# A change to a kernel

A Trainium2 kernel in raw Bass. Each change is traced through the code before it is run; then its result is given, and at the end why.

## The inputs

From the reference program:

~~~python
kernel_name = 'mk_flamingo_gated_d2_seqx_r8_975eb1'
~~~

The reference program's inputs, by name, type and shape:

~~~text
x: float32 [8, 128, 128]
ctx_1024: float32 [8, 128, 128]
g_xattn: float32 [2]
g_ffn: float32 [2]
L0_xattn_w_q: float32 [128, 128]
L0_xattn_b_q: float32 [128]
L0_xattn_w_k: float32 [128, 128]
L0_xattn_b_k: float32 [128]
L0_xattn_w_v: float32 [128, 128]
L0_xattn_b_v: float32 [128]
L0_xattn_w_o: float32 [128, 128]
L0_xattn_b_o: float32 [128]
L0_ffn_w_gate: float32 [512, 128]
L0_ffn_w_up: float32 [512, 128]
L0_ffn_w_down: float32 [128, 512]
L1_xattn_Wq: float32 [128, 128]
L1_xattn_bq: float32 [128]
L1_xattn_Wk: float32 [128, 128]
L1_xattn_bk: float32 [128]
L1_xattn_Wv: float32 [128, 128]
L1_xattn_bv: float32 [128]
L1_xattn_Wo: float32 [128, 128]
L1_xattn_bo: float32 [128]
L1_ffn_Wg: float32 [16, 128]
L1_ffn_We_gate: float32 [16, 64, 128]
L1_ffn_We_up: float32 [16, 64, 128]
L1_ffn_We_down: float32 [16, 128, 64]
L1_ffn_Ws_gate: float32 [256, 128]
L1_ffn_Ws_up: float32 [256, 128]
L1_ffn_Ws_down: float32 [128, 256]
L1_ffn_Wsg: float32 [1, 128]
~~~

## The kernel

This version passes the check below. Parts that the changes do not touch are left out, as marked.

~~~python
from contextlib import ExitStack
import numpy as np
import concourse.bass as bass
from concourse import mybir
F32 = mybir.dt.float32
BF16 = mybir.dt.bfloat16
ALU = mybir.AluOpType
ACT = mybir.ActivationFunctionType
AX = mybir.AxisListType
B, S, D = 8, 128, 128
H, DK = 16, 8
NB = 4
HG = H // NB
INNER = 512
KEYS = 8
HALF = 4
NE, HID, SHARED = 16, 64, 256
NR = NE + 1
NC = (NE * HID + SHARED) // 128
# ... lines 20 to 24 left out
A_WQ, A_WK, A_ID = 0, 128, 256
# ... lines 26 to 29 left out
L_WQ, L_WK, L_WV, L_WO, L_SEES, L_BO, L_BQ = (128 * k for k in range(7))
L_BK, L_BV = 896, 897
L_COLS = 898
def build(nc, x, ctxT, aw, fw, lw, sel, ew, out):
    es = ExitStack()
    with es:
# ... lines 36 to 47 left out
        bank = [Bank(i) for i in range(8)]
        x_all = sb("x_all", [128, B * D])
# ... lines 50 to 56 left out
        lws = sb("lws", [128, L_COLS])
        sels = sb("sels", [128, NC * 128], BF16)
        ews = sb("ews", [128, NC * 3 * 128 + NR])
        tg = sb("tg", [128, 4])
        stats = sb("stats", [128, B * 6])
        mv = sb("mv", [128, B * 2])
        ve = sb("ve", [128, B])
        mhalf = sb("mhalf", [128, B])
        rstd = sb("rstd", [128, B])
        ident = a[:, A_ID:A_ID + 128]
        vz = sb("vz", [128, B, NB, HG, 32])
        ob = sb("ob", [128, NB, 32])
        W = HALF * 128
        xn = sb("xn", [128, 2, W])
        xnT = sb("xnT", [128, 2, W])
        full = sb("full", [128, 4, W])
        rest1 = sb("rest1", [128, 4, W])
        qT = sb("qT", [128, B * S])
        kT = sb("kT", [128, B * S])
        km = sb("km", [128, B, HG, S])
        vraw = rest1[:, 0:2, :].rearrange("p u n -> p (u n)")
        raw3 = full[:, 0:2, 0:HALF * HALF * H].rearrange("p w (i t) -> p w i t", i=HALF)
        qm = sb("qm", [128, B, HG, S])
        mxs = sb("mxs", [128, 2, 2, 32], BF16)
        mT = sb("mT", [128, S], BF16)
        minus = sb("minus", [128, HG, S], BF16)
        pT = sb("pT", [128, NB, W])
        magic = sb("magic", [128, 2])
        gbo = sb("gbo", [128, D])
        gbo3 = sb("gbo3", [128, D])
        table = sb("table", [128, 2])
# ... lines 88 to 109 left out
        kb = sb("kb", [128, 2, W])
        vb = sb("vb", [128, 2, W])
        kq = sb("kq", [128, 2, W])
        vo = sb("vo", [128, 2, W])
        n3, nT3 = full[:, 0:2, :], full[:, 2:4, :]
# ... lines 115 to 120 left out
        n4 = sb("n4", [128, 2, W])
# ... lines 122 to 127 left out
        both = sb("both", [128, B, 1])
# ... lines 129 to 134 left out
        e_sil = full[:, 0:2, :]
        e_t = xnT
        e_h = rest1[:, 0:2, :]
        names = """ld_x0 ld_x1 ld_c0 ld_c1 ld_a1 ld_a2 ld_f ld_l ld_s ld_e stored idle_ok ident_ok const_ok gates_ok v_ok vz_zero ob_zero ob_ok minus_ok wT_zero
            ln_stats0 ln_stats1 ln_mv0 ln_mv1 ln_ve0 ln_ve1 ln_rstd0 ln_rstd1
# ... lines 140 to 144 left out
            k3s v3s n3r t3p t3s s3p m3r s3r p3r l3r r3r pn3r pt3p pt3s y3p x3r
            n4r t4p t4s lgp lgs r_top r_both r_two r_rest r_chosen r_le r_th r_wt r_split wTp wTs
            e_Gp e_gp e_up e_silr e_tr e_hr e_yp e_y2 e_res""".split()
        sm = {n: sem(n) for n in names}
# ... lines 149 to 152 left out
                           [list(flat.ap[0]), [HG * 32 + DK, NB], [32, HG], [1, DK]])
        J_K, J_X, J_Q, J_V = (0, 4), (1, 5), (2, 6), (3, 7)
        J_RAW, J_KQ, J_VO = 8, (10, 12), (11, 13)
        def group_max(p):
            return bank[2 * p][:, 0:2 * HG].rearrange("p (g v) -> p g v", g=2)
        def job_bank(m):
            if m >= J_KQ[0]:
                return bank[2 + m % 2]
            return bank[4 + m % 2]
        def tok(t, n, w=128):
            return t[:, bass.ts(n, w)]
        def spread_of(k):
            return (NC - 1) * (k // NC) + min(k % NC, NC - 2)
        XSTEPS = 3
        STEPS2 = 4
        @block.sync
        def _(sp):
            sp.dma_start(x_all[:, 0:W], x[:, 0:W]).then_inc(sm["ld_x0"], 16)
            sp.dma_start(a[:, 0:A_1], aw[:, 0:A_1]).then_inc(sm["ld_a1"], 16)
            sp.dma_start(x_all[:, W:2 * W], x[:, W:2 * W]).then_inc(sm["ld_x1"], 16)
# ... lines 173 to 175 left out
            for done, (first, last) in enumerate(((0, W), (W, W + W // 2), (W + W // 2, 2 * W))):
                sp.wait_ge(sm["e_res"], done + 1)
                sp.dma_start(out[:, first:last], x_all[:, first:last]).then_inc(sm["stored"], 16)
            sp.wait_ge(sm["stored"], 48)
        @block.gpsimd
        def _(pool):
# ... lines 182 to 192 left out
            def rstd_of(r, s):
                hs = slice(s * HALF, (s + 1) * HALF)
                pool.wait_ge(sm[f"ln_mv{s}"], HALF * (r + 1))
                nc.gpsimd.tensor_scalar(ve[:, hs], mv[:, :].rearrange("p (b t) -> p b t", t=2)[:, hs, 1], EPS, None,
                                        ALU.add).then_inc(sm[f"ln_ve{s}"], 1)
                pool.wait_ge(sm[f"ln_ve{s}"], r + 1)
                nc.gpsimd.tensor_tensor(rstd[:, hs], ve[:, hs], mhalf[:, hs], ALU.pow).then_inc(sm[f"ln_rstd{s}"], 1)
# ... lines 200 to 233 left out
            def own_tokens(w, s):
                product, done = ((kb, "k3s"), (vb, "v3s"))[w]
                pool.wait_ge(sm["ld_l"], 16)
                pool.wait_ge(sm["proj_out"], J_RAW + w + 1)
                seen = raw3[:, w, :, s * HALF * KEYS:(s + 1) * HALF * KEYS].rearrange("p i t -> p t i")
                nc.gpsimd.tensor_tensor(product[:, s, :].rearrange("p (t c i) -> p t c i", c=HALF, i=HALF),
                                        seen.unsqueeze(2).to_broadcast([128, HALF * KEYS, HALF, HALF]),
                                        lws[:, L_SEES:L_SEES + H].rearrange("p (c i) -> p c i", c=HALF).unsqueeze(1)
                                        .to_broadcast([128, HALF * KEYS, HALF, HALF]),
                                        ALU.mult).then_inc(sm[done], 1)
            def x_prepare(m):
                pool.wait_ge(sm["q_mv"], m + 1)
                nc.gpsimd.tensor_scalar(ve[:, m:m + 1], mv[:, 2 * m + 1:2 * m + 2], EPS, None,
                                        ALU.add).then_inc(sm["q_ve"], 1)
                pool.wait_ge(sm["q_ve"], m + 1)
                nc.gpsimd.tensor_tensor(rstd[:, m:m + 1], ve[:, m:m + 1], mhalf[:, m:m + 1],
                                        ALU.pow).then_inc(sm["q_rstd"], 1)
                pool.wait_ge(sm["q_rstd"], m + 1)
                nc.gpsimd.tensor_scalar(tok(f_xn, m), tok(x_all, m), mv[:, 2 * m:2 * m + 1], rstd[:, m:m + 1],
                                        ALU.subtract, ALU.mult).then_inc(sm["q_xn"], 1)
            def x_dequant(m):
                pool.wait_ge(sm["q_step"], XSTEPS * m + 2)
                pool.wait_ge(sm["w_clip"], 1)
                nc.gpsimd.tensor_scalar(f_deq[:, 0, m:m + 1], f_a[:, 1, m:m + 1], fclip[:, 0:1], 0.5,
                                        ALU.mult, ALU.mult).then_inc(sm["q_deq"], 1)
                pool.wait_ge(sm["q_deq"], 2 * m + 1)
                nc.gpsimd.tensor_scalar(f_deq[:, 1, m:m + 1], f_a[:, 1, m:m + 1], fclip[:, 1:2],
                                        f_deq[:, 0, m:m + 1], ALU.mult, ALU.mult).then_inc(sm["q_deq"], 1)
            def gated_up(m):
# ... lines 263 to 267 left out
                nc.gpsimd.tensor_tensor(f_p[:, u, :], f_sil[:, u, :], f_up_s[:, u, :], ALU.mult).then_inc(sm["f_pr"], 1)
            spread_values(0)
            for n in range(B):
                causal(n, 0)
                causal(n, 1)
                if n == 0:
# ... lines 274 to 289 stand in the diff
                    spread_values(1)
                elif n == 2:
# ... lines 292 to 313 stand in the diff
                last = nc.gpsimd.tensor_scalar(n3[:, 1, b * D:(b + 1) * D], tok(x_all, HALF + b),
                                               mv[:, 2 * (HALF + b):2 * (HALF + b) + 1], rstd[:, HALF + b:HALF + b + 1],
                                               ALU.subtract, ALU.mult)
            last.then_inc(sm["n3r"], 1)
            bias_into_x(1)
            rstd_of(2, 1)
        @block.scalar
        def _(act):
            act.dma_start(cT[:, 0:W], ctxT[:, 0:W]).then_inc(sm["ld_c0"], 16)
            act.dma_start(a[:, A_1:A_COLS], aw[:, A_1:A_COLS]).then_inc(sm["ld_a2"], 16)
            act.dma_start(cT[:, W:2 * W], ctxT[:, W:2 * W]).then_inc(sm["ld_c1"], 16)
            act.dma_start(lws[:, :], lw).then_inc(sm["ld_l"], 16)
            act.dma_start(sels[:, :], sel).then_inc(sm["ld_s"], 16)
            act.wait_ge(sm["ld_a1"], 16)
            nc.scalar.activation(tg[:, :], a[:, A_GX:A_GX + 4], ACT.Tanh).then_inc(sm["gates_ok"], 1)
# ... lines 329 to 345 left out
            def layer1_copy(w):
                proj_ready(J_RAW + w)
                act.wait_ge(sm["ld_l"], 16)
                nc.scalar.activation(raw3[:, w, :, :].rearrange("p i t -> p (i t)"),
# ... lines 350 to 352 left out
            def kq_copy(s):
                proj_ready(J_KQ[s])
                nc.scalar.activation(kq[:, s, :], job_bank(J_KQ[s])[:, :], ACT.Copy).then_inc(sm["proj_out"], 1)
            def vo_copy(s):
                proj_ready(J_VO[s])
                nc.scalar.activation(vo[:, s, :], job_bank(J_VO[s])[:, :], ACT.Copy).then_inc(sm["proj_out"], 1)
# ... lines 359 to 401 left out
            nc.scalar.activation(gbo[:, :], a[:, A_BO:A_BO + D], ACT.Copy, scale=tg[:, 0:1]).then_inc(sm["gbo_ok"], 1)
            act.wait_ge(sm["ld_l"], 16)
            nc.scalar.activation(gbo3[:, :], lws[:, L_BO:L_BO + D], ACT.Copy,
                                 scale=tg[:, 1:2]).then_inc(sm["gbo3_ok"], 1)
# ... lines 406 to 434 left out
            def hidden_scale(n):
                u = n % 2
                act.wait_ge(sm["f_hstep"], STEPS2 * n + 3)
                if n >= 2:
                    act.wait_ge(sm["f_hTp"], n - 1)
                nc.scalar.activation(f_ht[:, u, :], f_h[:, u, :], ACT.Identity,
                                     scale=f_ah[:, n, 2:3], bias=magic[:, 0:1]).then_inc(sm["f_htr"], 1)
            def hT_copy(n):
                u = n % 2
                act.wait_ge(sm["f_hTp"], n + 1)
                nc.scalar.activation(f_hqT[:, u, :], bank[4][:, :], ACT.Identity,
                                     bias=magic[:, 1:2]).then_inc(sm["f_hTs"], 1)
            def xT3_copy(s):
                act.wait_ge(sm["t3p"], s + 1)
                nc.scalar.activation(nT3[:, s, :], bank[6 + s][:, :], ACT.Copy).then_inc(sm["t3s"], 1)
            def exp3(s):
                act.wait_ge(sm["s3r"], s + 1)
                nc.scalar.activation(p3[:, s, :], s3[:, s, :], ACT.Exp, scale=SCALE).then_inc(sm["p3r"], 1)
            def pT3_copy(s):
                act.wait_ge(sm["pt3p"], s + 1)
                nc.scalar.activation(pT3[:, s, :], bank[7][:, :], ACT.Copy).then_inc(sm["pt3s"], 1)
# ... lines 456 to 471 left out
            def wT_copy(s):
                act.wait_ge(sm["wTp"], s + 1)
                act.wait_ge(sm["wT_zero"], 1)
                nc.scalar.activation(wT[0:3 * NR, s * W:(s + 1) * W], bank[6 + s][:, :].bitcast(BF16)[0:3 * NR, 0:W],
                                     ACT.Copy).then_inc(sm["wTs"], 1)
            for n in range(B):
# ... lines 478 to 498 left out
                if n >= 4:
                    hT_copy(n - 4)
# ... lines 501 to 505 left out
                elif n == 1:
# ... lines 507 to 509 left out
                elif n == 2:
# ... lines 511 to 514 left out
                elif n == 3:
# ... lines 516 to 520 left out
                if n == 3:
                    weights_scaled(2)
            exp(B - 1, 2)
            exp(B - 1, 3)
# ... lines 525 to 560 stand in the diff
                    act.wait_ge(sm["e_tr"], k - 1)
                nc.scalar.activation(e_sil[:, k % 2, :], bank[k % 2][:, :], ACT.Silu).then_inc(sm["e_silr"], 1)
                if k == 0:
                    xT3_copy(1)
                elif k == 1:
                    wT_copy(0)
                elif k == 2:
                    exp3(1)
                elif k == 4:
                    pT3_copy(1)
                elif k == 6:
                    xT4_copy(1)
                elif k == 7:
                    logits_copy(1)
                    shared_tanh(1)
                elif k == 8:
                    chosen_tanh(1)
                elif k == 9:
                    wT_copy(1)
        @block.vector
        def _(dve):
            V = nc.vector
            V.memset(idle[:, :], 1.0).then_inc(sm["idle_ok"], 1)
            def aggregate(r, s):
                dve.wait_ge(sm[f"ln_stats{s}"], HALF * (r + 1))
                for b in range(s * HALF, (s + 1) * HALF):
                    V.bn_aggr(mv[:, 2 * b:2 * b + 2], stats[:, 6 * b:6 * b + 6]).then_inc(sm[f"ln_mv{s}"], 1)
# ... lines 588 to 590 left out
            def normalize(dst, n):
                return V.tensor_scalar(dst, tok(x_all, n), mv[:, bass.ds(2 * n, 1)], rstd[:, bass.ds(n, 1)],
                                       ALU.subtract, ALU.mult)
            def input_stats(s):
                dve.wait_ge(sm[f"ld_x{s}"], 16)
                for b in range(s * HALF, (s + 1) * HALF):
                    V.bn_stats(stats[:, 6 * b:6 * b + 6], x_all[:, b * D:(b + 1) * D]).then_inc(sm[f"ln_stats{s}"], 1)
                aggregate(0, s)
            def normalize_half(s):
                wait_rstd(0, s)
                for b in range(HALF):
                    last = normalize(xn[:, s, b * D:(b + 1) * D], HALF * s + b)
                last.then_inc(sm["a_xn"], 1)
            def k_masked(s):
                dve.wait_ge(sm["proj_out"], J_K[s] + 1)
                dve.wait_ge(sm["ld_a1"], 16)
                for v in range(HG):
                    V.tensor_scalar(km[:, HALF * s:HALF * (s + 1), v, :],
                                    kT[:, s * W:(s + 1) * W].rearrange("p (b t) -> p b t", b=HALF),
                                    a[:, A_MK + v:A_MK + v + 1], None, ALU.mult).then_inc(sm["km_ok"], 1)
            def q_masked(s, v):
                dve.wait_ge(sm["proj_out"], J_Q[s] + 1)
                V.tensor_scalar(qm[:, HALF * s:HALF * (s + 1), v, :],
                                qT[:, s * W:(s + 1) * W].rearrange("p (b t) -> p b t", b=HALF),
                                a[:, A_MK + v:A_MK + v + 1], None, ALU.mult).then_inc(sm["qm_ok"], 1)
# ... lines 616 to 625 left out
            def weight_scales():
                dve.wait_ge(sm["w_sum"], 1)
                V.tensor_scalar(fmean[:, :], bank[4][:, 0:3], 1.0 / (INNER * D), None, ALU.mult).then_inc(sm["w_mean"], 1)
# ... lines 629 to 632 left out
                V.tensor_tensor(fdown[:, :], fclip[:, 2:3], tg[:, 2:3], ALU.mult).then_inc(sm["w_deq"], 1)
            def heads_out(n):
# ... lines 635 to 637 left out
                V.tensor_tensor(oT[:, :], bank[6 + n % 2][:, 0:S], rl[:, :], ALU.mult).then_inc(sm["a_on"], 1)
            def residual(n):
                dve.wait_ge(sm["a_y"], n + 1)
                V.scalar_tensor_tensor(tok(x_all, n), bank[6 + n % 2][:, 2 * S:3 * S], tg[:, 0:1], tok(x_all, n),
                                       ALU.mult, ALU.add).then_inc(sm["a_res"], 1)
            def layer_stats(n):
                dve.wait_ge(sm["a_res"], n + 1)
                V.bn_stats(tok(stats, n, 6), tok(x_all, n)).then_inc(sm["q_st"], 1)
                dve.wait_ge(sm["q_st"], n + 1)
                V.bn_aggr(mv[:, 2 * n:2 * n + 2], stats[:, 6 * n:6 * n + 6]).then_inc(sm["q_mv"], 1)
# ... lines 648 to 651 left out
            def split_max(n, p):
# ... lines 653 to 659 left out
                V.tensor_tensor(mxs[:, p, :, HG:2 * HG], group_max(p), mxs[:, p, :, 0:HG],
                                ALU.subtract).then_inc(sm["a_mid"], 1)
# ... lines 662 to 671 left out
            def hidden(m):
# ... lines 673 to 677 left out
                V.tensor_tensor(f_h[:, u, :], bank[5][:, :], f_p[:, u, :], ALU.mult).then_inc(sm["f_hr"], 1)
            def hidden_steps(m):
# ... lines 680 to 690 left out
                V.tensor_scalar(f_ah[:, m, 3:4], f_ah[:, m, 1:2], fdown[:, 0:1], None,
                                ALU.mult).then_inc(sm["f_hstep"], 1)
            def ffn_residual(m):
                dve.wait_ge(sm["f_yp"], m + 1)
                dve.wait_ge(sm["f_hstep"], STEPS2 * (m + 1))
                V.scalar_tensor_tensor(tok(x_all, m), bank[4][:, 0:D], f_ah[:, m, 3:4], tok(x_all, m),
                                       ALU.mult, ALU.add).then_inc(sm["f_res"], 1)
                dve.wait_ge(sm["f_res"], m + 1)
                V.bn_stats(tok(stats, m, 6), tok(x_all, m)).then_inc(sm[f"ln_stats{m // HALF}"], 1)
            for n in range(B):
# ... lines 701 to 713 left out
                elif n >= 4:
# ... lines 715 to 729 left out
                elif n == 1:
                    weights_clipped(0)
                elif n == 2:
                    q_masked(1, 0)
                    q_masked(1, 1)
                elif n == 3:
# ... lines 736 to 738 left out
            def layer1_normalize(r, dst, s, done):
                wait_rstd(r, s)
                for b in range(HALF):
                    last = normalize(dst[:, s, b * D:(b + 1) * D], HALF * s + b)
                last.then_inc(sm[done], 1)
            def softmax3_args(s):
                dve.wait_ge(sm["s3p"], s + 1)
                V.tensor_reduce(m3[:, s, :].rearrange("p (b h) -> p b h", h=H),
                                bank[7 * s][:, :].rearrange("p (b j h) -> p b h j", b=HALF, h=H), AX.X,
                                ALU.max).then_inc(sm["m3r"], 1)
                dve.wait_ge(sm["m3r"], s + 1)
                V.tensor_tensor(s3[:, s, :].rearrange("p (b j h) -> p b j h", b=HALF, h=H),
                                bank[7 * s][:, :].rearrange("p (b j h) -> p b j h", b=HALF, h=H),
                                m3[:, s, :].rearrange("p (b h) -> p b h", h=H).unsqueeze(2)
                                .to_broadcast([128, HALF, KEYS, H]), ALU.subtract).then_inc(sm["s3r"], 1)
            def softmax3_normalize(s):
                dve.wait_ge(sm["p3r"], s + 1)
                V.tensor_reduce(m3[:, s, :].rearrange("p (b h) -> p b h", h=H),
                                p3[:, s, :].rearrange("p (b j h) -> p b h j", b=HALF, h=H), AX.X,
                                ALU.add).then_inc(sm["l3r"], 1)
# ... lines 759 to 761 left out
                V.tensor_tensor(pn3[:, s, :].rearrange("p (b j h) -> p b j h", b=HALF, h=H),
                                p3[:, s, :].rearrange("p (b j h) -> p b j h", b=HALF, h=H),
                                l3[:, s, :].rearrange("p (b h) -> p b h", h=H).unsqueeze(2)
                                .to_broadcast([128, HALF, KEYS, H]), ALU.mult).then_inc(sm["pn3r"], 1)
            def residual3(s):
                dve.wait_ge(sm["y3p"], s + 1)
                dve.wait_ge(sm["x_bo3"], s + 1)
                xs = x_all[:, s * W:(s + 1) * W]
                V.scalar_tensor_tensor(xs, bank[7][:, :], tg[:, 1:2], xs, ALU.mult, ALU.add).then_inc(sm["x3r"], 1)
                dve.wait_ge(sm["x3r"], s + 1)
                for b in range(s * HALF, (s + 1) * HALF):
                    V.bn_stats(stats[:, 6 * b:6 * b + 6], x_all[:, b * D:(b + 1) * D]).then_inc(sm[f"ln_stats{s}"], 1)
                aggregate(2, s)
            def router_pick(s):
# ... lines 776 to 784 left out
                V.scalar_tensor_tensor(le[:, hs, :], lg[:, hs, 0:NE], 2.0, both[:, hs, :].to_broadcast([128, HALF, NE]),
                                       ALU.mult, ALU.subtract).then_inc(sm["r_le"], 1)
# ... lines 787 to 792 left out
            def router_weights(s):
# ... lines 794 to 797 left out
                V.scalar_tensor_tensor(wt[:, hs, :], th[:, hs, :], 1.0, chosen[:, hs, :],
                                       ALU.add, ALU.mult).then_inc(sm["r_wt"], 1)
# ... lines 800 to 802 left out
                V.tensor_tensor(wr1[:, hs, :], wt[:, hs, :], whi[:, hs, 0, :], ALU.subtract).then_inc(sm["r_split"], 1)
                dve.wait_ge(sm["r_split"], 4 * s + 2)
                V.tensor_copy(whi[:, hs, 1, :], wr1[:, hs, :]).then_inc(sm["r_split"], 1)
                dve.wait_ge(sm["r_split"], 4 * s + 3)
                V.tensor_tensor(whi[:, hs, 2, :], wr1[:, hs, :], whi[:, hs, 1, :],
                                ALU.subtract).then_inc(sm["r_split"], 1)
            dve.wait_ge(sm["ld_l"], 16)
# ... lines 810 to 838 stand in the diff
                    .then_inc(sm["e_res"], 1)
            def gate_times_up(k):
                u = k % 2
                dve.wait_ge(sm["e_silr"], k + 1)
                dve.wait_ge(sm["e_up"], k + 1)
                V.tensor_tensor(e_t[:, u, :], e_sil[:, u, :], bank[2 + u][:, :], ALU.mult).then_inc(sm["e_tr"], 1)
            for k in range(2 * NC):
                u = k % 2
                if k != 1:
                    gate_times_up(k)
                if k == 0:
                    gate_times_up(1)
                dve.wait_ge(sm["e_tr"], k + 1)
                dve.wait_ge(sm["e_Gp"], spread_of(k) + 1)
                if k >= 2:
                    dve.wait_ge(sm["e_yp"], k - 1)
                V.tensor_tensor(e_h[:, u, :], e_t[:, u, :], bank[4 + spread_of(k) % 2][:, :],
                                ALU.mult).then_inc(sm["e_hr"], 1)
                if k == 1:
                    softmax3_args(1)
                elif k == 2:
                    softmax3_normalize(1)
                elif k == 4:
                    residual3(1)
                elif k == 5:
                    layer1_normalize(2, n4, 1, "n4r")
                elif k == 7:
                    router_pick(1)
                elif k == 8:
                    router_weights(1)
                if k == NC:
                    dve.wait_ge(sm["e_yp"], NC)
                    moe_residual(0, 6, 0, W)
            dve.wait_ge(sm["e_y2"], 1)
            moe_residual(1, 7, 0, W // 2)
            dve.wait_ge(sm["e_yp"], 2 * NC)
            moe_residual(1, 6, W // 2, W)
        @block.tensor
        def _(pe):
            mm = nc.tensor.matmul
            def keep_busy(t, count):
                for _ in range(count):
                    mm(bank[t][:, 0:2 * S], idle[:, 0:128], idle[:, :], start=True, stop=True)
# ... lines 882 to 887 left out
            keep_busy(0, 28)
            pe.wait_ge(sm["ld_a1"], 16)
            def x_transposes(s):
                pe.wait_ge(sm["a_xn"], s + 1)
                job_bank_free(J_X[s])
                for b in range(HALF):
                    last = nc.tensor.transpose(job_bank(J_X[s])[:, b * S:(b + 1) * S], xn[:, s, b * D:(b + 1) * D], ident)
                last.then_inc(sm["proj"], 1)
# ... lines 896 to 907 left out
            def v_proj(s):
                pe.wait_ge(sm["ld_a2"], 16)
                job_bank_free(J_V[s])
                for b in range(HALF):
                    last = mm(job_bank(J_V[s])[:, b * D:(b + 1) * D],
                              cT[:, (HALF * s + b) * S:(HALF * s + b + 1) * S],
                              a[:, A_WV:A_WV + D], start=True, stop=True)
                last.then_inc(sm["proj"], 1)
            def weight_sums():
# ... lines 917 to 919 left out
                mm(bank[4][:, 0:3], ones_sq[:, :], fabs[:, :], start=True, stop=True).then_inc(sm["w_sum"], 1)
            def layer1_proj(w):
# ... lines 922 to 924 left out
                for i in range(HALF):
                    for c in range(HALF):
                        last = mm(job_bank(J_RAW + w)[strip(c), i * B * KEYS:(i + 1) * B * KEYS],
# ... lines 928 to 930 left out
                last.then_inc(sm["proj"], 1)
            def keys_times_queries(s):
                pe.wait_ge(sm["k3s"], s + 1)
                job_bank_free(J_KQ[s])
                mm(job_bank(J_KQ[s])[:, :], lws[:, L_WQ:L_WQ + D], kb[:, s, :],
                   start=True, stop=True).then_inc(sm["proj"], 1)
            def values_times_outputs(s):
                pe.wait_ge(sm["v3s"], s + 1)
                job_bank_free(J_VO[s])
                for b in range(HALF):
                    last = mm(job_bank(J_VO[s])[:, b * D:(b + 1) * D], vb[:, s, b * S:(b + 1) * S],
                              lws[:, L_WO:L_WO + D], start=True, stop=True)
                last.then_inc(sm["proj"], 1)
            def y_proj(n):
                pe.wait_ge(sm["a_on"], n + 1)
                mm(bank[6 + n % 2][:, 2 * S:3 * S], oT[:, :], a[:, A_WO:A_WO + D], start=True, stop=True).then_inc(sm["a_y"], 1)
# ... lines 947 to 972 left out
            def subtract_max(n, p):
                pe.wait_ge(sm["a_mTs"], 2 * n + p + 1)
                if n == 0 and p == 0:
                    pe.wait_ge(sm["minus_ok"], 1)
                for v in range(HG):
                    for j in (2 * p, 2 * p + 1):
                        last = mm(bank[j][:, v * S:(v + 1) * S], minus[strip(j), v, :], mT[strip(j), :],
                                  start=False, stop=True, skip_group_check=True)
                        if v == HG - 1:
                            last.then_inc(sm["a_T"], 1)
            def heads(n, p):
# ... lines 984 to 989 left out
                for j in (2 * p, 2 * p + 1):
# ... lines 991 to 994 left out
                    for g in range(HG):
                        last = mm(bank[6 + n % 2][strip(g), S:2 * S], ob[:, j, :], pT[:, j, g * S:(g + 1) * S],
                                  start=False, stop=(j == NB - 1), skip_group_check=True)
                    last.then_inc(sm["a_PV"], 1)
            def xq_transpose(m):
                pe.wait_ge(sm["q_xs"], m + 1)
                if m:
                    pe.wait_ge(sm["f_us"], m)
                else:
                    pe.wait_ge(sm["proj_out"], J_RAW + 2)
                if m >= 2:
                    pe.wait_ge(sm["f_res"], m - 1)
                nc.tensor.transpose(bank[4][:, 0:S], tok(f_t, m), ident).then_inc(sm["f_xqTp"], 1)
            def gate_up(m):
                pe.wait_ge(sm["f_xqTs"], m + 1)
                if m == 0:
                    pe.wait_ge(sm["w_q"], 2)
                else:
                    pe.wait_ge(sm["f_th"], m)
                    pe.wait_ge(sm["f_hr"], m)
                mm(bank[5][:, :], f_xqT[:, bass.ts(m, S)], fq[:, 0, :], start=True, stop=True).then_inc(sm["f_gp"], 1)
                mm(bank[4][:, :], f_xqT[:, bass.ts(m, S)], fq[:, 1, :], start=True, stop=True).then_inc(sm["f_up"], 1)
            def h_transposes(m):
                u = m % 2
                pe.wait_ge(sm["f_htr"], m + 1)
                pe.wait_ge(sm["f_us"], min(m + 2, B))
                if m:
                    pe.wait_ge(sm["f_res"], m)
                for c in range(4):
                    last = nc.tensor.transpose(bank[4][:, c * S:(c + 1) * S],
                                               f_ht[:, u, c * 128:(c + 1) * 128], ident)
                last.then_inc(sm["f_hTp"], 1)
            def down(m):
                u = m % 2
                pe.wait_ge(sm["f_hTs"], m + 1)
                if m == 0:
                    pe.wait_ge(sm["w_q"], 3)
                for c in range(4):
                    last = mm(bank[4][:, 0:D], f_hqT[:, u, c * S:(c + 1) * S], fq[:, 2, c * D:(c + 1) * D],
                              start=(c == 0), stop=(c == 3))
                last.then_inc(sm["f_yp"], 1)
            k_proj(0)
            keep_busy(0, 10)
            x_transposes(0)
            keep_busy(0, 4)
# ... lines 1040 to 1046 left out
            scores(0, 1)
            v_proj(0)
            max_rows(0, 0)
            transposed_scores(0, 0)
            subtract_max(0, 0)
# ... lines 1052 to 1070 stand in the diff
                elif n == 2:
                    layer1_proj(0)
                score_masks(n, 1)
                max_rows(n, 0)
# ... lines 1075 to 1099 stand in the diff
                return last
            def x3_transposes(s):
                pe.wait_ge(sm["n3r"], s + 1)
                each(s, lambda b, c: nc.tensor.transpose(bank[6 + s][:, c], n3[:, s, c], ident)).then_inc(sm["t3p"], 1)
            def scores3_bias(s):
                if s == 1:
                    pe.wait_ge(sm["t3s"], 2)
                mm(bank[7 * s][:, :], lws[:, L_BQ:L_BQ + 128], kb[:, s, :], start=True, stop=False)
            def scores3(s):
                pe.wait_ge(sm["t3s"], s + 1)
                each(s, lambda b, c: mm(bank[7 * s][:, c], nT3[:, s, c], kq[:, s, c],
                                        start=False, stop=(b == HALF - 1))).then_inc(sm["s3p"], 1)
            def p3_transposes(s):
                pe.wait_ge(sm["pn3r"], s + 1)
                each(s, lambda b, c: nc.tensor.transpose(bank[7][:, c], pn3[:, s, c], ident)).then_inc(sm["pt3p"], 1)
            def y3_proj(s):
                pe.wait_ge(sm["pt3s"], s + 1)
                each(s, lambda b, c: mm(bank[7][:, c], pT3[:, s, c], vo[:, s, c],
                                        start=True, stop=True)).then_inc(sm["y3p"], 1)
            def x4_transposes(s):
                pe.wait_ge(sm["n4r"], s + 1)
                pe.wait_ge(sm["x3r"], s + 1)
                each(s, lambda b, c: nc.tensor.transpose(bank[6 + s][:, c], n4[:, s, c], ident))\
                    .then_inc(sm["t4p"], 1)
            def logits(s):
                pe.wait_ge(sm["t4s"], s + 1)
                each(s, lambda b, c: mm(bank[6 + s][:, b * NR:(b + 1) * NR], nT4[:, s, c],
                                        ews[:, NC * 3 * 128:NC * 3 * 128 + NR],
                                        start=True, stop=True)).then_inc(sm["lgp"], 1)
            def w_transposes(s):
                pe.wait_ge(sm["r_split"], 4 * s + 4)
                pe.wait_ge(sm["lgs"], s + 1)
                each(s, lambda b, c: nc.tensor.transpose(
# ... lines 1133 to 1136 left out
            def hidden_proj(k):
                s, c, u = k // NC, k % NC, k % 2
                if k >= 2:
                    pe.wait_ge(sm["e_silr"], k - 1)
                mm(bank[u][:, :], expert(c)[0], nT4[:, s, :], start=True, stop=True).then_inc(sm["e_gp"], 1)
                if k >= 2:
                    pe.wait_ge(sm["e_tr"], k - 1)
                mm(bank[2 + u][:, :], expert(c)[1], nT4[:, s, :], start=True, stop=True).then_inc(sm["e_up"], 1)
            def spread_weights(k):
                s, c, m = k // NC, k % NC, spread_of(k)
                if c == NC - 1:
                    return
                pe.wait_ge(sm["wTs"], s + 1)
                if m >= 2:
                    pe.wait_ge(sm["e_hr"], max(j for j in range(k) if spread_of(j) == m - 2) + 1)
                mm(bank[4 + m % 2][:, :], sels[:, c * 128:(c + 1) * 128], wT[:, s * W:(s + 1) * W],
                   start=True, stop=True).then_inc(sm["e_Gp"], 1)
            def down_proj(k):
                s, c, u = k // NC, k % NC, k % 2
                pe.wait_ge(sm["e_hr"], k + 1)
                for b in range(HALF):
                    t = 7 if s == 1 and b < 2 else 6
                    if k == NC and b == 2:
                        pe.wait_ge(sm["e_res"], 1)
                    last = mm(bank[t][:, b * D:(b + 1) * D], e_h[:, u, b * S:(b + 1) * S], expert(c)[2],
                              start=(c == 0 and (b == 0 or s == 1 and b == 2)), stop=(c == NC - 1),
                              skip_group_check=True)
# ... lines 1164 to 1215 stand in the diff
                if 0 < k < 2 * NC - 2:
                    hidden_proj(k + 2)
                if k == 3:
                    p3_transposes(1)
                down_proj(k)
                if k == 3:
                    y3_proj(1)
                elif k == 5:
                    x4_transposes(1)
                elif k == 6:
                    logits(1)
                elif k == 8:
                    w_transposes(1)
def kernel(**inputs):
    import concourse.bacc as bacc
    import ml_dtypes
    from concourse.bass_utils import run_bass_kernel_spmd
    i = {k: np.asarray(v) for k, v in inputs.items()}
    f32 = np.float32
    def out_rows(w):
# ... lines 1236 to 1255 left out
    sees = (np.arange(D)[:, None] // DK == np.arange(S)[None, :] % H).astype(f32)
# ... lines 1257 to 1265 left out
    down = down_chunks(np.concatenate([i["L1_ffn_We_down"].transpose(1, 0, 2).reshape(D, NE * HID),
# ... lines 1267 to 1278 left out
~~~

## The check

Each version is built for the chip and then run in the instruction-level simulator with its race detector on. The run must end, and the outputs must be finite and agree with the reference within bounds. A version can fail by a data race, a semaphore race, a deadlock, NaN or inf, wrong values, a read of memory that it has not written, or a refusal by the build. The simulator fills memory that was never written with NaN and refuses most reads of bytes that still belong to an earlier tile.

## Change 1, to the kernel above

~~~diff
--- before.py
+++ after.py
@@ -274,16 +274,16 @@
                     bias_into_x0(0)
                 elif n == 1:
                     bias_into_x0(1)
-                elif n == B - 1:
-                    rstd_of(1, 0)
+                else:
+                    x_dequant(n - 2)
+                    if n == B - 1:
+                        rstd_of(1, 0)
                 causal(n, 2)
                 causal(n, 3)
                 if n >= 1:
                     x_prepare(n - 1)
                 if n >= 2:
                     gated_up(n - 2)
-                if n >= 1:
-                    x_dequant(n - 1)
                 if n == 0:
                     nc.gpsimd.memset(wT[:, :], 0.0).then_inc(sm["wT_zero"], 1)
                 elif n == 1:
@@ -292,22 +292,21 @@
                     own_tokens(0, 0)
                 elif n == 3:
                     own_tokens(1, 0)
-                elif n == 4:
-                    own_tokens(0, 1)
-                elif n == 5:
-                    own_tokens(1, 1)
             def bias_into_x(s):
                 pool.wait_ge(sm["gbo3_ok"], 1)
                 pool.wait_ge(sm["n3r"], s + 1)
                 xs = x_all[:, s * W:(s + 1) * W].rearrange("p (b d) -> p b d", d=D)
                 nc.gpsimd.tensor_tensor(xs, xs, gbo3[:, :].unsqueeze(1).to_broadcast([128, HALF, D]),
                                         ALU.add).then_inc(sm["x_bo3"], 1)
+            x_dequant(6)
+            own_tokens(0, 1)
             bias_into_x(0)
             x_prepare(7)
             gated_up(6)
+            own_tokens(1, 1)
             x_dequant(7)
+            rstd_of(2, 0)
             gated_up(7)
-            rstd_of(2, 0)
             rstd_of(1, 1)
             pool.wait_ge(sm["ln_rstd1"], 2)
             for b in range(HALF):
@@ -525,36 +524,36 @@
             gate_tanh(5)
             tanh_plus_one(5)
             up_copy(5)
+            kq_copy(0)
+            vo_copy(0)
             hidden_scale(4)
             hT_copy(4)
-            kq_copy(0)
-            vo_copy(0)
+            xT3_copy(0)
             x_scaled(6)
-            xT3_copy(0)
             xqT_copy(6)
             gate_tanh(6)
+            exp3(0)
             tanh_plus_one(6)
             up_copy(6)
+            pT3_copy(0)
             hidden_scale(5)
-            exp3(0)
             hT_copy(5)
             x_scaled(7)
             xqT_copy(7)
             kq_copy(1)
+            vo_copy(1)
             gate_tanh(7)
             tanh_plus_one(7)
             up_copy(7)
-            pT3_copy(0)
             hidden_scale(6)
             hT_copy(6)
-            vo_copy(1)
-            hidden_scale(7)
-            nc.scalar.activation(table[:, 0:1], tg[:, 0:1], ACT.Silu)
-            hT_copy(7)
             xT4_copy(0)
             logits_copy(0)
             shared_tanh(0)
             chosen_tanh(0)
+            hidden_scale(7)
+            nc.scalar.activation(table[:, 0:1], tg[:, 0:1], ACT.Silu)
+            hT_copy(7)
             for k in range(2 * NC):
                 act.wait_ge(sm["e_gp"], k + 1)
                 if k >= 2:
@@ -810,29 +809,29 @@
             residual(6)
             layer_stats(6)
             hidden_steps(4)
+            layer1_normalize(1, n3, 0, "n3r")
             hidden(5)
-            layer1_normalize(1, n3, 0, "n3r")
             heads_out(7)
+            softmax3_args(0)
             x_steps(6)
             ffn_residual(4)
             residual(7)
             layer_stats(7)
+            softmax3_normalize(0)
             hidden_steps(5)
-            softmax3_args(0)
             hidden(6)
             x_steps(7)
+            residual3(0)
             ffn_residual(5)
-            softmax3_normalize(0)
             hidden_steps(6)
+            layer1_normalize(2, n4, 0, "n4r")
             hidden(7)
-            residual3(0)
             ffn_residual(6)
             hidden_steps(7)
-            layer1_normalize(2, n4, 0, "n4r")
+            router_pick(0)
+            router_weights(0)
             ffn_residual(7)
             aggregate(1, 1)
-            router_pick(0)
-            router_weights(0)
             def moe_residual(s, t, first, last):
                 xs = x_all[:, s * W + first:s * W + last]
                 V.scalar_tensor_tensor(xs, bank[t][:, first:last], tg[:, 3:4], xs, ALU.mult, ALU.add)\
@@ -1052,19 +1051,19 @@
             k_proj(1)
             for n in range(1, B):
                 score_masks(n, 0)
-                if n >= 5:
-                    down(n - 5)
                 max_rows(n - 1, 1)
                 scores(n, 0)
                 transposed_scores(n - 1, 1)
+                if n >= 5:
+                    down(n - 5)
                 if n >= 2:
                     y_proj(n - 2)
+                subtract_max(n - 1, 1)
                 if n >= 3:
                     xq_transpose(n - 3)
-                subtract_max(n - 1, 1)
+                heads(n - 1, 0)
                 if n >= 3:
                     gate_up(n - 3)
-                heads(n - 1, 0)
                 if n == 1:
                     x_transposes(1)
                     weight_sums()
@@ -1075,25 +1074,26 @@
                 scores(n, 1)
                 transposed_scores(n, 0)
                 subtract_max(n, 0)
+                heads(n - 1, 1)
                 if n >= 4:
                     h_transposes(n - 4)
-                heads(n - 1, 1)
                 if n == 1:
                     q_proj(1)
                     v_proj(1)
                 elif n == 2:
                     layer1_proj(1)
-            down(3)
             max_rows(B - 1, 1)
             transposed_scores(B - 1, 1)
+            down(3)
             y_proj(B - 2)
+            subtract_max(B - 1, 1)
             xq_transpose(5)
-            subtract_max(B - 1, 1)
+            heads(B - 1, 0)
             gate_up(5)
-            heads(B - 1, 0)
+            keys_times_queries(0)
+            values_times_outputs(0)
+            heads(B - 1, 1)
             h_transposes(4)
-            heads(B - 1, 1)
-            down(4)
             def each(s, f):
                 for b in range(HALF):
                     last = f(b, slice(b * S, (b + 1) * S))
@@ -1164,52 +1164,48 @@
                     if k == 2 * NC - 1 and b == 1:
                         last.then_inc(sm["e_y2"], 1)
                 last.then_inc(sm["e_yp"], 1)
-            keys_times_queries(0)
-            values_times_outputs(0)
             scores3_bias(0)
+            x3_transposes(0)
+            keep_busy(1, 3)
+            down(4)
+            y_proj(B - 1)
+            scores3(0)
+            xq_transpose(6)
+            keep_busy(1, 6)
+            gate_up(6)
+            keep_busy(1, 14)
+            p3_transposes(0)
             keep_busy(1, 4)
-            x3_transposes(0)
-            y_proj(B - 1)
+            y3_proj(0)
+            h_transposes(5)
+            keep_busy(1, 5)
+            down(5)
+            keys_times_queries(1)
+            values_times_outputs(1)
+            xq_transpose(7)
             keep_busy(1, 4)
-            xq_transpose(6)
-            scores3(0)
-            gate_up(6)
+            gate_up(7)
+            keep_busy(1, 8)
+            h_transposes(6)
             keep_busy(1, 6)
-            h_transposes(5)
+            down(6)
             keep_busy(1, 6)
-            down(5)
-            xq_transpose(7)
-            keep_busy(1, 6)
-            keys_times_queries(1)
-            gate_up(7)
-            keep_busy(1, 4)
-            p3_transposes(0)
-            values_times_outputs(1)
-            h_transposes(6)
-            y3_proj(0)
-            keep_busy(1, 4)
-            down(6)
-            keep_busy(1, 8)
-            h_transposes(7)
-            keep_busy(1, 8)
-            down(7)
-            keep_busy(1, 10)
             x4_transposes(0)
             keep_busy(1, 5)
             pe.wait_ge(sm["ld_e"], 16)
             logits(0)
             pe.wait_ge(sm["proj_out"], J_VO[1] + 1)
             hidden_proj(0)
+            h_transposes(7)
             hidden_proj(1)
-            x3_transposes(1)
+            down(7)
             w_transposes(0)
             hidden_proj(2)
             pe.wait_ge(sm["ld_s"], 16)
             pe.wait_ge(sm["f_res"], B)
             spread_weights(0)
             spread_weights(1)
-            scores3_bias(1)
-            scores3(1)
+            x3_transposes(1)
             for k in range(2 * NC):
                 if 0 < k < 2 * NC - 1:
                     spread_weights(k + 1)
~~~

### Trace

1. Hunks in order.
- Pool loop: `x_dequant` moves one trip later, as `x_dequant(n - 2)`. `own_tokens(0, 1)` and `own_tokens(1, 1)` leave the loop for the tail (`kb`, `vb`, `k3s`, `v3s`).
- Pool tail: `x_dequant(6)` is added and `rstd_of(2, 0)` moves before `gated_up(7)` (`ln_mv0`, `ln_rstd0`).
- Scalar tail: the half-0 copies and `exp3(0)` move earlier; `vo_copy(1)` moves before `gate_tanh(7)`; `hidden_scale(7)` and `hT_copy(7)` move behind `chosen_tanh(0)`.
- Vector tail: the half-0 layer-3 calls move earlier among the `hidden` and `ffn_residual` calls.
- Tensor loop: `down`, `xq_transpose`, `gate_up` and `h_transposes` each move later within a trip (banks 4, 5).
- Tensor, after the loop: `keys_times_queries(0)` and `values_times_outputs(0)` move before `heads(B - 1, 1)` (banks 2, 3).
- Tensor tail: reordered, with new `keep_busy(1, ...)` counts. `scores3_bias(1)` and `scores3(1)` are removed and `x3_transposes(1)` moves to just before the `k` loop (bank 7; `s3p`, `t3p`).

2. Pool dequant indices. The branch is `else`, so n = 2 gives m = 0, n = 3 gives m = 1, and n = 7 gives m = 5. The tail supplies 6 and 7. Each m from 0 to 7 occurs once and in order, so `pool.wait_ge(sm["q_deq"], 2 * m + 1)` keeps its meaning. In trip n, `x_dequant(n - 2)` still precedes `gated_up(n - 2)`. The wait `q_step >= 3m + 2` rests on work for an earlier m than before, so it is not harder to meet.

3. Own tokens. The order of calls is (0,0), (1,0), (0,1), (1,1), so `k3s` and `v3s` each reach 2. On the Tensor queue `keys_times_queries(1)` waits `k3s >= 2` after `down(5)`. On Pool, (1,1) stands behind `gated_up(6)`, which needs the up half of `gate_up(6)` copied. `gate_up(6)` is issued before `values_times_outputs(1)`, so no cycle arises here.

4. Does `rstd_of(2, 0)` before `gated_up(7)` close a cycle? It waits `ln_mv0 >= 12`, from `aggregate(2, 0)` in `residual3(0)`. Vector runs `hidden(6)`, `x_steps(7)`, then `residual3(0)`. `hidden(6)` needs `gated_up(6)` and `x_steps(7)` needs `x_prepare(7)`, both earlier on Pool. `residual3(0)` needs `y3p >= 1` from `y3_proj(0)`, which stands before `h_transposes(5)`, and `x_bo3 >= 1` from `bias_into_x(0)`. `hidden(7)`, which needs `gated_up(7)`, follows `layer1_normalize(2, n4, 0, "n4r")`. This wait can be met.

5. The half-0 chain across Tensor, Scalar and Vector. `scores3(0)` waits `t3s >= 1`; Scalar reaches `xT3_copy(0)` after `hT_copy(4)`, which needs `h_transposes(4)`, issued earlier. Vector's `softmax3_args(0)` then gives `s3r`. `ffn_residual(4)` follows it, and `xq_transpose(6)` waits `f_res >= 5`; both `down(4)` and `scores3(0)` are ahead of that transpose. `p3_transposes(0)` waits `pn3r >= 1`, from `softmax3_normalize(0)` after `layer_stats(7)`, which depends on `y_proj(B - 1)`, already issued. Scalar's `pT3_copy(0)` follows `up_copy(6)`, whose `gate_up(6)` is issued before `p3_transposes(0)`. `xq_transpose(7)` waits `f_res >= 6`; `down(5)` and `y3_proj(0)` precede it. No stall is found.

6. The last FFN block. `h_transposes(7)` waits `f_htr >= 8`, given by `hidden_scale(7)`, now behind `xT4_copy(0)`, `logits_copy(0)` and the router tanh copies. Their feeders, `x4_transposes(0)` and `logits(0)`, are issued before `h_transposes(7)`, and `router_pick(0)` follows `hidden_steps(7)`, which needs `hidden(7)`. `down(7)` then permits `ffn_residual(7)`. That chain is ordered.

7. Banks 2 and 3. `job_bank(10)` is `bank[2 + 0]`, bank 2, and job 11 is bank 3. These are also the score banks of j = 2 and 3 for n = 7, read by `exp(B - 1, 2)` and `exp(B - 1, 3)`. `keys_times_queries(0)` waits `k3s >= 1`, met long before, and then calls `job_bank_free(J_KQ[0])`. Formerly `heads(B - 1, 1)` stood in front, and it consumes the `pT` which those exps write. The printed lines do not show what `job_bank_free` waits for; its body is left out. The exposure stays possible and is not established.

8. Half 1 of layer 3. What signals `s3p`? The only increment in the printed code is in `scores3`: `start=False, stop=(b == HALF - 1))).then_inc(sm["s3p"], 1)`, where `each` returns the last matmul, so one call adds 1. The old tail called `scores3(0)` and, after `spread_weights(1)`, `scores3_bias(1)` and `scores3(1)`: total 2. The new tail calls `scores3(0)` once. After `spread_weights(1)` it reads `x3_transposes(1)` and then `for k in range(2 * NC):`.

9. Could the half-1 calls stand inside the `k` loop? The old hunk covers lines 1164 to 1215, and its last line is `spread_weights(k + 1)`. The printed kernel resumes at once with `if 0 < k < 2 * NC - 2:`, then `hidden_proj(k + 2)`, `p3_transposes(1)` at k = 3, `down_proj(k)`, `y3_proj(1)` at k = 3, `x4_transposes(1)` at 5, `logits(1)` at 6 and `w_transposes(1)` at 8. None is `scores3(1)`, and no left-out range lies between. The final value of `s3p` is therefore 1.

10. Who waits for 2? The Vector loop at k = 1 calls `softmax3_args(1)`, whose first line is `dve.wait_ge(sm["s3p"], s + 1)`, that is, `s3p >= 2`. NC = (16*64 + 256) / 128 = 10, so the loop runs k = 0 to 19 and k = 1 is reached. Before it, k = 0 performs `gate_times_up(0)` and `gate_times_up(1)`, then the `e_hr` product; k = 1 performs its own product, and then the wait never ends.

11. Following the stop. Scalar at k = 2 calls `exp3(1)`, waiting `s3r >= 2`, which Vector would give only after that wait. Tensor at k = 2 needs `e_hr >= 3` in `down_proj(2)`, whose product is in Vector's k = 2 trip. Sync waits `e_res >= 1`, raised first by `moe_residual` at k = NC. All four stay blocked, whatever the timing.

12. Weighing. The missing `scores3(1)` is certain on every schedule: `s3p` ends at 1 against a wait for 2. The early write of banks 2 and 3 would be met sooner if `job_bank_free` did not cover the exps, but no printed line shows that, so it ranks second. The forecast is that the run stops with Vector held in `softmax3_args(1)`.

Verdict before the run: it deadlocks (chance of passing: 2 in 100).

### Result

The version failed with a data race.

~~~text
PsumBankConflict: PSUM bank conflict (core 0): PE WRITE(banks1) and the earlier Activation READ(banks1) both use PSUM bank 2, partitions 0-31, and nothing orders them: the earlier instruction is Activation instruction #115 and engine PE is only synchronized with Activation instructions through #114.
Prior Instruction I-631 : ACT Activation wait:S[a_PV]>=27 out=[dt.float32@pT_set+1024:[[2048, 128], [1, 512]]] in=[dt.float32@banks1_set:[[1024, 128], [1, 512]], 0, 0.3535533905932738, 0] func=ActivationFunctionType.Exp  update:S[a_exp]++1
Current Instruction I-2362 :  PE Matmult wait:S[proj_out]>=9 out=[dt.float32@banks1_set:[[1024, 128], [1, 512]]] in=[dt.float32@kb_set:[[1024, 128], [1, 512]], dt.float32@lws_set:[[898, 128], [1, 128]]] start_tensor_calc=True stop_tensor_calc=True tile_size=(128, 128) tile_position=(0, 0)  update:S[proj]++1
~~~

## Trying a fix

PE's `keys_times_queries(0)` writes bank 2 (reads `kb`, `lws`; waits `proj_out` >= 9) against Activation #115, `exp(B - 1, 2)`: `pT` offset 1024, `a_PV` >= 27. PE is ordered only through #114. Moving both calls ahead of `heads(B - 1, 1)`, which consumes that `pT`, opened this; bank 3 has the same slip. Calls after the heads supply the order and need no counted wait. Three more order slips are printed. `own_tokens(0, 1)` reads `full[:, 0]` after `rstd_of(1, 0)` has released Vector's n3 write there. `s3p` ends at 1 against a wait for 2. `x3_transposes(1)` stands behind `spread_weights(0)`, which needs `wT_copy(0)`, itself behind `xT3_copy(1)`, which waits for those transposes.

~~~diff
--- before.py
+++ after.py
@@ -278,4 +278,5 @@
                     x_dequant(n - 2)
                     if n == B - 1:
+                        own_tokens(0, 1)
                         rstd_of(1, 0)
                 causal(n, 2)
@@ -300,5 +301,4 @@
                                         ALU.add).then_inc(sm["x_bo3"], 1)
             x_dequant(6)
-            own_tokens(0, 1)
             bias_into_x(0)
             x_prepare(7)
@@ -1091,7 +1091,7 @@
             heads(B - 1, 0)
             gate_up(5)
+            heads(B - 1, 1)
             keys_times_queries(0)
             values_times_outputs(0)
-            heads(B - 1, 1)
             h_transposes(4)
             def each(s, f):
@@ -1200,4 +1200,5 @@
             hidden_proj(1)
             down(7)
+            x3_transposes(1)
             w_transposes(0)
             hidden_proj(2)
@@ -1206,5 +1207,6 @@
             spread_weights(0)
             spread_weights(1)
-            x3_transposes(1)
+            scores3_bias(1)
+            scores3(1)
             for k in range(2 * NC):
                 if 0 < k < 2 * NC - 1:
~~~

The heads likely wait for both exps and so order banks 2 and 3. `own_tokens(0, 1)` is ahead of the release of n3 and needs only the long-met `proj_out` >= 9. `x3_transposes(1)` follows `down(7)`, which its input needs, and precedes the spread. `scores3(1)` brings `s3p` to 2. The remaining risk is the left-out buffer aliases of `s3`, `p3` and `pn3`, since the half-0 work now runs earlier; otherwise the printed waits form no cycle. Chance of passing: 77 in 100.

The patched version passed the check.

The pass confirms the patch as a whole and no hunk alone; it was not run on a chip. It cures the fault. Three placements are given up: the key and value products ahead of `heads(B - 1, 1)`, `own_tokens(0, 1)` in the Pool tail, and `x3_transposes(1)` behind the spreads. The products still stand earlier than before change 1, ahead of `h_transposes(4)`, and `own_tokens(0, 1)` still stands later, in trip 7 instead of trip 4. That call also waits `ld_l` >= 16, which "needs only" left out; `own_tokens(0, 0)` has already passed that wait. "Three more order slips" is inexact: the `s3p` shortage is a removed call. The `full[:, 0]` race is partly a guess, since `wait_rstd` is left out; the heads' waits are another.

## Why change 1 failed

The deciding rule is the race detector's, and the Trainium skill's PSUM page agrees. Two engines on one bank and quadrant with nothing ordering them can raise `PSUM_COLLISION` and corrupt data, and here scores could be overwritten before they are read. Before the change, `heads(B - 1, 1)` stood between the exps and both moved calls. A chip is exposed to harm (not run).

The trace in hindsight. Step 7 met the place and let it go: "The exposure stays possible and is not established." It named the lost `heads(B - 1, 1)`, but left open that `job_bank_free` might cover the exps. That helper takes only a job number and already serves jobs in bank 5, such as `job_bank_free(J_X[s])`. The moved call and the bank arithmetic pointed to a lost order on `a_exp`. Step 12 then ranked a later stop above this conflict.

The count of steps 8 and 9 stands on the code (not run alone): `s3p` can reach only 1 against a wait for 2, but this lies beyond the conflict. The patched version restores `scores3_bias(1)` and `scores3(1)`.

Steps 10 to 12 put the stop in the wrong place, because the trace missed an earlier cycle. Tensor's `spread_weights(0)` waits `wTs` >= 1, from `wT_copy(0)` in Scalar's k = 1 trip. Scalar's k = 0 trip must first pass `xT3_copy(1)`, which waits `t3p` >= 2, and the change moved `x3_transposes(1)` behind `spread_weights(0)`. Vector would then stop at k = 0, in `gate_times_up(1)` on `e_silr` >= 2, so the waits that steps 10 and 11 name at k = 1 and k = 2 would not be reached.

Step 3 counted `k3s` and `v3s` but not the storage: `raw3` and `n3` are both views of `full`, so moving `own_tokens(0, 1)` behind `rstd_of(1, 0)` likely lost an order against Vector's write (no run showed it).

To carry over. When a PSUM write moves ahead of matmuls that consume an engine's output, check which semaphore still orders that engine's read of the bank. Here, a wait on projection copies did not cover the exps that `heads(B - 1, 1)` had covered.
